# Two-group cross-attention: reordered prologue fills and weight staging, output weights moved into the first body of each group, layer-norm steps regrouped

A Trainium2 kernel in raw Bass, reviewed for correctness before it was run.

## The reference

~~~python
import numpy as np
import jax
import jax.numpy as jnp
def _softmax(x, axis=-1):
    return jax.nn.softmax(x, axis=axis)
def _gelu(x):
    return jax.nn.gelu(x, approximate=True)
def _silu(x):
    return jax.nn.silu(x)
def _sigmoid(x):
    return jax.nn.sigmoid(x)
def _layernorm(x, axis=-1, eps=1e-05):
    m = jnp.mean(x, axis=axis, keepdims=True)
    v = jnp.var(x, axis=axis, keepdims=True)
    return (x - m) / jnp.sqrt(v + eps)
def _scatter_add(tgt, idx, src, axis=0):
    return tgt.at[idx].add(src)
def _segment_sum(src, seg, n):
    return jax.ops.segment_sum(src, seg, n)
kernel_name = 'mk_xattn_seq_d1_seqx_r2_822750'
def setup_inputs(seed: int=0):
    np.random.seed(seed)
    _w = jnp.asarray
    def _rec_inputs():
        import jax
        import jax.numpy as jnp
        _rk = jax.random.key(seed)
        x = -0.0002928 + 1 * jax.random.normal(jax.random.fold_in(_rk, 1), (16, 512, 512), jnp.float32)
        _lenS = 512 - jax.random.randint(jax.random.fold_in(_rk, 7), (16,), 0, max(1, 512 // 4) + 1, jnp.int32)
        _lenS2 = 512 - jax.random.randint(jax.random.fold_in(_rk, 8), (16,), 0, max(1, 512 // 4) + 1, jnp.int32)
        _ctx_1024P = jax.random.normal(jax.random.fold_in(_rk, 11), (16, 16, 512), jnp.float32)
        _ctx_1024c = jax.random.dirichlet(jax.random.fold_in(_rk, 511), 0.3 * jnp.ones((16,), jnp.float32), (16, 512))
        _ctx_1024t = jnp.einsum('bsk,bkd->bsd', _ctx_1024c, _ctx_1024P)
        _ctx_1024t = _ctx_1024t * jax.lax.rsqrt(jnp.mean(jnp.square(_ctx_1024t)) + 1e-12) * 0.953939
        ctx_1024 = -1.39393e-06 + 0.999914 * (_ctx_1024t + 0.3 * jax.random.normal(jax.random.fold_in(_rk, 611), (16, 512, 512), jnp.float32))
        _validS = jnp.arange(512)[None, :] < _lenS[:, None]
        _validS2 = jnp.arange(512)[None, :] < _lenS2[:, None]
        _causal = jnp.tril(jnp.ones((512, 512), dtype=bool))
        mask_Bx1xSxS2_fk1 = jnp.where(jnp.broadcast_to(_validS2[:, None, None, :], (16, 1, 512, 512)), 1.0, 0.0).astype(jnp.float32)
        return (x, ctx_1024, mask_Bx1xSxS2_fk1)
    x, ctx_1024, mask_Bx1xSxS2_fk1 = _rec_inputs()
    def _L0_xattn_setup():
        import jax, jax.numpy as jnp
        import numpy as np
        B, S, D = (2, 1024, 512)
        H, DH = (16, 64)
        LN_EPS = 1e-05
        key = jax.random.key(seed)
        ks = jax.random.split(key, 12)
        scale = 1.0 / np.sqrt(D)
        inp = {'q': jax.random.normal(ks[0], (B, S, D), jnp.float32), 'k': jax.random.normal(ks[1], (B, S, D), jnp.float32), 'v': jax.random.normal(ks[2], (B, S, D), jnp.float32), 'mask': (jax.random.uniform(ks[3], (B, 1, S, S)) < 0.9).astype(jnp.float32), 'Wq': jax.random.normal(ks[4], (D, H * DH), jnp.float32) * scale, 'bq': jnp.zeros((H * DH,), jnp.float32), 'Wk': jax.random.normal(ks[5], (D, H * DH), jnp.float32) * scale, 'bk': jnp.zeros((H * DH,), jnp.float32), 'Wv': jax.random.normal(ks[6], (D, H * DH), jnp.float32) * scale, 'bv': jnp.zeros((H * DH,), jnp.float32), 'Wo': jax.random.normal(ks[7], (H * DH, D), jnp.float32) * scale, 'bo': jnp.zeros((D,), jnp.float32), 'gamma': jnp.ones((D,), jnp.float32), 'beta': jnp.zeros((D,), jnp.float32)}
        return inp
    _L0_xattn_all = _L0_xattn_setup()
    _L0_xattn_in = {k: v for k, v in _L0_xattn_all.items() if k in ('Wq', 'bq', 'Wk', 'bk', 'Wv', 'bv', 'Wo', 'bo', 'gamma', 'beta')}
    del _L0_xattn_all
    return {'x': x, 'ctx_1024': ctx_1024, 'mask_Bx1xSxS2_fk1': mask_Bx1xSxS2_fk1, 'L0_xattn_Wq': _L0_xattn_in['Wq'], 'L0_xattn_bq': _L0_xattn_in['bq'], 'L0_xattn_Wk': _L0_xattn_in['Wk'], 'L0_xattn_bk': _L0_xattn_in['bk'], 'L0_xattn_Wv': _L0_xattn_in['Wv'], 'L0_xattn_bv': _L0_xattn_in['bv'], 'L0_xattn_Wo': _L0_xattn_in['Wo'], 'L0_xattn_bo': _L0_xattn_in['bo'], 'L0_xattn_gamma': _L0_xattn_in['gamma'], 'L0_xattn_beta': _L0_xattn_in['beta']}
def reference(x, ctx_1024, mask_Bx1xSxS2_fk1, L0_xattn_Wq, L0_xattn_bq, L0_xattn_Wk, L0_xattn_bk, L0_xattn_Wv, L0_xattn_bv, L0_xattn_Wo, L0_xattn_bo, L0_xattn_gamma, L0_xattn_beta):
    import jax
    import jax.numpy as jnp
    def _L0_xattn_ref(q, k, v, mask, Wq, bq, Wk, bk, Wv, bv, Wo, bo, gamma, beta):
        import jax, jax.numpy as jnp
        import numpy as np
        B, S, D = (2, 1024, 512)
        H, DH = (16, 64)
        LN_EPS = 1e-05
        b, s, _ = q.shape
        Q = (q @ Wq + bq).reshape(b, s, H, DH).transpose(0, 2, 1, 3)
        K = (k @ Wk + bk).reshape(b, s, H, DH).transpose(0, 2, 1, 3)
        V = (v @ Wv + bv).reshape(b, s, H, DH).transpose(0, 2, 1, 3)
        scores = jnp.einsum('bhqd,bhkd->bhqk', Q, K) / jnp.sqrt(jnp.float32(DH))
        scores = scores * mask
        attn = jax.nn.softmax(scores, axis=-1)
        ctx = jnp.einsum('bhqk,bhkd->bhqd', attn, V)
        ctx = ctx.transpose(0, 2, 1, 3).reshape(b, s, H * DH)
        out = ctx @ Wo + bo
        x = q + out
        mu = jnp.mean(x, axis=-1, keepdims=True)
        var = jnp.var(x, axis=-1, keepdims=True)
        return (x - mu) * jax.lax.rsqrt(var + LN_EPS) * gamma + beta
    x = _L0_xattn_ref(x, ctx_1024, ctx_1024, mask_Bx1xSxS2_fk1, L0_xattn_Wq, L0_xattn_bq, L0_xattn_Wk, L0_xattn_bk, L0_xattn_Wv, L0_xattn_bv, L0_xattn_Wo, L0_xattn_bo, L0_xattn_gamma, L0_xattn_beta)
    return x
_drawn_inputs = setup_inputs
def setup_inputs(seed=0):
    import zlib
    import numpy as np
    out = dict(_drawn_inputs(seed))
    spreads = {'L0_xattn_bq': (0.0, 0.35),
     'L0_xattn_bk': (0.0, 2.0),
     'L0_xattn_bv': (0.0, 0.1),
     'L0_xattn_bo': (0.0, 0.1),
     'L0_xattn_gamma': (1.0, 0.2),
     'L0_xattn_beta': (0.0, 0.1)}
    factors = {}
    for name, (base, spread) in spreads.items():
        noise = np.random.default_rng([zlib.crc32(name.encode()), seed]).standard_normal(out[name].shape)
        drawn = base * np.exp(spread * noise) if base else spread * noise
        out[name] = jnp.asarray(drawn.astype(out[name].dtype))
    for name, factor in factors.items():
        out[name] = (out[name] * factor).astype(out[name].dtype)
    return out
~~~

## The kernel before

This version passed the check below.

Parts that the change does not touch are left out, as marked.

~~~python
from contextlib import ExitStack
import concourse.bass as bass
from concourse import mybir
F32 = mybir.dt.float32
F32R = mybir.dt.float32r
ALU = mybir.AluOpType
ACT = mybir.ActivationFunctionType
P = 128
B, S, D = 16, 512, 512
H, DH = 16, 64
GROUPS = 2
GH = H // GROUPS
GW = GH * DH
PAIRS = GH // 2
QT, KT, DT = S // P, S // P, D // P
SCORE_SCALE = 1.0 / 8.0
LN_EPS = 1e-05
RAW_SLOTS = 4
ROW_TILES = QT + KT
SPLIT_TILES = ROW_TILES + KT
LAST = GROUPS * B - 1
DMA = 16
SCORE_BANKS, PT_BANKS, CTX_BANKS = 2, 2, 1
FILL_PARTS = {"Q": DT, "K": DT, "V": DT, "O": PAIRS, "X": 1, "C": 1}
FILL_BANKS = 3
FILL_BANK = dict(zip(
    "O0 O1 O2 Q2 K2 O3 Q3 X0 K3 X1 X2 X3 C0 C1 Q0 C2 C3 K0 V0 Q1 K1 V1 V2 V3".split(),
    (1, 2, 0, 2, 1, 0, 2, 1, 0, 2, 1, 0, 2, 1, 0, 2, 1, 2, 0, 1, 2, 1, 2, 0)))
def whole(*names):
    return [(name[0], int(name[1]), part) for name in names for part in range(FILL_PARTS[name[0]])]
def some(name, *parts):
    return [(name[0], int(name[1]), part) for part in parts]
SCHEDULE = [
    (some("O0", 0, 1, 2) + some("O1", 0, 1, 2) + some("O2", 0) + some("O0", 3) + some("O1", 3) + some("O2", 1),
     (1, 2, 2, 2, 1, 1, 1, 0)),
    (some("O2", 2, 3) + whole("Q2", "K2"), (2, 2, 2, 2, 1, 1, 0, 0)),
    (whole("O3", "Q3"), (1, 2, 2, 2, 1, 0, 0, 0)),
    (whole("X0", "K3", "X1", "X2", "X3", "C0"), (2, 2, 2, 1, 0, 1, 1, 0)),
    (whole("C1", "Q0", "C2", "C3"), (2, 2, 1, 1, 0, 1, 0, 0)),
    (whole("K0") + some("V0", 0, 1, 2), (1, 2, 2, 2, 0, 0, 0, 0)),
    (whole("Q1", "K1"), (1, 2, 2, 2, 1, 0, 0, 0)),
    (some("V1", 0, 1, 2) + some("V2", 0, 1, 2) + some("V0", 3) + some("V1", 3) + some("V3", 0, 1) + some("V2", 3) +
     some("V3", 2, 3), (1, 2, 2, 1, 1, 3, 2, 1)),
]
PARTS = {}
for _slot, (_parts, _counts) in enumerate(SCHEDULE):
    assert sum(_counts) == len(_parts)
    for _step, _count in enumerate(_counts):
        PARTS[_slot, _step], _parts = _parts[:_count], _parts[_count:]
LN_STEPS = {
    (1, 4): ("stats", 0), (1, 6): ("stats", 1), (2, 0): ("aggregate", 0), (2, 1): ("stats", 2), (2, 2): ("aggregate", 1),
    (2, 5): ("center", 0), (2, 6): ("stats", 3), (2, 7): ("center", 1), (3, 0): ("aggregate", 2),
    (3, 1): ("aggregate", 3), (5, 5): ("center", 2), (5, 6): ("center", 3),
    (7, 0): ("scale", 0), (7, 1): ("scale", 1), (7, 2): ("scale", 2), (7, 3): ("scale", 3)}
def fills_for(slot, step, start, end, turn):
    return sorted((f for at in range(8) for f in fills(slot, at, start, end) if turn(f[0], at) == step),
                  key=lambda f: f[0] in "QK")
def scalar_turn(kind, at):
    return at + 1 if kind in "QK" and at < 3 else at
def vector_turn(kind, at):
    if kind in "QK":
        return min(max(4, at + 1), 7)
    return at + 1 if at == 0 or (kind == "O" and 4 <= at < 7) else at
POOL_SPLITS = {("K", 3): (3, 6), ("Q", 0): (5, 0)}
PROLOGUE_FILLS = [("X", t) for t in range(QT)] + [("Q", 0), ("Q", 1)] + [("C", t) for t in range(KT)] + \
    [("K", 0), ("K", 1)] + [("V", t) for t in range(KT)]
def is_ahead(kind, k):
    return kind in "XCV" or (kind in "KQ" and k < 2)
def parts_of(slot, step, start, end):
    return [p for p in PARTS[slot, step] if not (p[0] == "O" and start) and not (is_ahead(p[0], p[1]) and end)]
def fills(slot, step, start, end):
    return [(kind, k) for kind, k, part in parts_of(slot, step, start, end) if part == FILL_PARTS[kind] - 1]
WEIGHT_ORDER = ("qkvo", "vqko")
WEIGHTS_AT = {(1, 7): ("v", 0), (2, 5): ("v", 1), (3, 0): ("q", 0), (3, 5): ("q", 1), (4, 0): ("k", 0), (4, 5): ("k", 1)}
OUT_WEIGHTS_AT = {(4, 4): ("o", 0), (5, 4): ("o", 1)}
def weights_at(g, slot, step, first, last):
    table = WEIGHTS_AT if last and g < GROUPS - 1 else OUT_WEIGHTS_AT if first and g > 0 else {}
    return [table[slot, step]] if (slot, step) in table else []
def weight_no(g, w, half):
    return 8 * g + 2 * WEIGHT_ORDER[g].index(w) + half + 1
def cross_attention(nc, x, c, mask, wq, bq, wk, bk, wv, bv, wo, bo, gamma, beta, out):
    ctx = ExitStack()
    with ctx:
        def sb(name, shape, dt=F32):
            return ctx.enter_context(nc.sbuf_tensor(name, shape, dt))
        def ps(name, shape):
            return ctx.enter_context(nc.psum_tensor(name, shape, F32))
        def sem(name):
            return ctx.enter_context(nc.semaphore(name))
        partial = nc.dram_tensor("partial", (B, S, D), F32, kind="Internal").ap()
        w_hi = {w: sb(f"w{w}_hi", [P, DT, GW], F32R) for w in "qkv"}
        w_lo = {w: sb(f"w{w}_lo", [P, DT, GW], F32R) for w in "qkv"}
        w_hi["o"] = sb("wo_hi", [P, PAIRS, D], F32R)
        w_lo["o"] = sb("wo_lo", [P, PAIRS, D], F32R)
        xT = {t: (sb(f"{t}T_hi", [P, DT, S], F32R), sb(f"{t}T_lo", [P, DT, S], F32R)) for t in "cx"}
        q_stack = sb("q_stack", [P, 2, 2, S], F32R)
        k_twice = sb("k_twice", [P, 2, 2, 2, S], F32R)
        v_sb = sb("v_sb", [P, KT, 2 * GW], F32R)
        mask_sb = sb("mask_sb", [P, QT, S])
        acc = sb("acc", [P, QT, D])
        raw = sb("raw", [P, RAW_SLOTS, D])
        probs = sb("probs", [P, 2, QT, S])
        pT_hi = sb("pT_hi", [P, KT, S], F32R)
        pT_lo = sb("pT_lo", [P, KT, S], F32R)
        ctxT_hi = sb("ctxT_hi", [P, PAIRS, S], F32R)
        ctxT_lo = sb("ctxT_lo", [P, PAIRS, S], F32R)
        ctxT = sb("ctxT", [P, S])
        gamma_b, beta_b, bo_b = sb("gamma_b", [P, D]), sb("beta_b", [P, D]), sb("bo_b", [P, D])
        ident = sb("ident", [P, P])
        bias_col = {n: sb(f"b{n}_col", [P, GROUPS * PAIRS]) for n in "qkv"}
        row_max, neg_max = sb("row_max", [P, 2, QT]), sb("neg_max", [P, 2, QT])
        row_sum, inv_sum = sb("row_sum", [P, 2, QT]), sb("inv_sum", [P, 2, QT])
        w_stage = sb("w_stage", [P, DT // 2, GW])
        pair_stage = sb("pair_stage", [P, S])
        stats, moments = sb("stats", [P, QT, 6]), sb("moments", [P, QT, 2])
        eps4, half4 = sb("eps4", [P, QT]), sb("half4", [P, QT])
        var_eps, rstd = sb("var_eps", [P, QT]), sb("rstd", [P, QT])
# ... lines 118 to 164 left out
        def tile_no(n, kind, k):
            return n * SPLIT_TILES + "XCV".index(kind) * KT + k + 1
        def pair_no(n, p):
            return n * PAIRS + p + 1
# ... lines 169 to 183 left out
        def batch_of(it, kind, k):
            if kind == "O":
                return it - 1
            return it + 1 if is_ahead(kind, k) else it
        def weight_place(g, w, half):
            no = weight_no(g, w, half)
# ... lines 190 to 192 left out
            return w_stage[:, :, :], w_in[4], (no - weight_no(0, "v", 1)) * DMA
        def group_of(g, kind, k, first, last):
            if kind == "O":
                return g - first
            return g + (is_ahead(kind, k) and last)
        def batches(eng, body):
            for g in range(GROUPS):
                body(g, 0, True, False)
                with eng.Fori(1, B - 1) as b:
# ... lines 202 to 207 left out
        def head_at(it, h):
            if h < GH:
                return it, h
            return (None, None) if isinstance(it, int) and it == LAST else (it + 1, h - GH)
        def columns_of(kind, half, tile):
            return xT[kind.lower()][half][:, :, tile * P:(tile + 1) * P]
        def v_part(tile, half):
            view = v_sb[:, tile, :].rearrange("p (j a e) -> p j a e", a=4, e=DH)
            return view[:, :, 1:3, :] if half else view[:, :, 0:4:3, :]
        block = ctx.enter_context(nc.Block())
        @block.sync
        def _(sp):
            def load_raw(n, b, j):
                if not (isinstance(n, int) and n * ROW_TILES + j < RAW_SLOTS):
                    sp.wait_ge(x_ready, n * ROW_TILES + j - RAW_SLOTS + 1)
                src, t = (x, j) if j < QT else (c, j - QT)
                sp.dma_start(raw[:, j % RAW_SLOTS, :], src[b, t * P:(t + 1) * P, :]).then_inc(
                    raw_in[j % RAW_SLOTS], DMA)
            def duplicate_keys(n, p):
                sp.wait_ge(*pair_split(n, "K", p))
                for ab, (a, z) in ((0, (slice(0, DH), slice(DH, P))), (1, (slice(DH, P), slice(0, DH)))):
# ... lines 229 to 239 left out
            def store(g, it, b, q):
                if g == 0:
                    sp.wait_ge(acc_added, out_no(it, q))
                else:
                    sp.wait_ge(normed, (it - B) * QT + q + 1)
                dst = (partial, out)[g]
                sp.dma_start(dst[b, q * P:(q + 1) * P, :], acc[:, q, :]).then_inc(stored[q], DMA)
            def load_weight(g, w, half):
                no = weight_no(g, w, half)
                if g == 0 and w == "v":
                    sp.wait_ge(w_split, no - 4)
                elif weight_no(g, w, half) > weight_no(0, "o", 0):
                    sp.wait_ge(w_split, no - 1)
                cols = slice(g * GW, (g + 1) * GW)
                src = wo[cols, :] if w == "o" else {"q": wq, "k": wk, "v": wv}[w][:, cols]
                src = src.rearrange("(j p) n -> p j n", p=P)[:, 2 * half:2 * half + 2, :]
                place, arrived, _ = weight_place(g, w, half)
                sp.dma_start(place, src).then_inc(arrived, DMA)
            def prologue():
                for j in range(QT):
                    load_raw(0, 0, j)
                load_weight(0, "q", 0)
                load_weight(0, "q", 1)
                load_weight(0, "k", 0)
                load_weight(0, "k", 1)
                for j in range(QT, ROW_TILES):
                    load_raw(0, 0, j)
                load_weight(0, "v", 0)
                load_weight(0, "v", 1)
                for q in range(QT):
                    load_mask(0, 0, q)
                load_weight(0, "o", 0)
                duplicate_keys(0, 0)
                duplicate_keys(0, 1)
                for dst, vec in ((bo_b, bo), (gamma_b, gamma), (beta_b, beta)):
                    sp.dma_start(dst[:, :], vec.partition_broadcast(P)).then_inc(rows_in, DMA)
                load_weight(0, "o", 1)
            def body(g, b, first, last):
                it = b + g * B
                start, end = g == 0 and first, g == GROUPS - 1 and last
                next_b = 0 if last else b + 1
                new_weights = last and not end
                def renew_acc():
                    if not start:
                        for q in range(QT):
                            store(g - first, it - 1, B - 1 if first else b - 1, q)
                    for q in range(QT):
                        load_acc(g, it, b, q)
                if not end:
                    for j in range(RAW_SLOTS):
                        load_raw(it + 1, next_b, j)
                if new_weights:
                    load_weight(g + 1, "v", 0)
                duplicate_keys(it, 2)
                if new_weights:
                    load_weight(g + 1, "v", 1)
                if g == 0:
                    renew_acc()
                if new_weights:
                    load_weight(g + 1, "q", 0)
                if not end:
                    for j in range(RAW_SLOTS, RAW_SLOTS + 2):
                        load_raw(it + 1, next_b, j)
                duplicate_keys(it, 3)
                if not end:
                    for j in range(RAW_SLOTS + 2, ROW_TILES):
                        load_raw(it + 1, next_b, j)
                if new_weights:
                    for w, half in (("q", 1), ("k", 0), ("k", 1)):
                        load_weight(g + 1, w, half)
                if first and g > 0:
                    for half in range(2):
                        load_weight(g, "o", half)
                if not end:
                    duplicate_keys(it + 1, 0)
                    for q in range(QT):
                        load_mask(it + 1, next_b, q)
                    duplicate_keys(it + 1, 1)
                if g == 1:
                    renew_acc()
            prologue()
            batches(sp, body)
            for q in range(QT):
                store(GROUPS - 1, LAST, B - 1, q)
            for q in range(QT):
                sp.wait_ge(stored[q], GROUPS * B * DMA)
        @block.tensor
        def _(pe):
            def three_products(bank, lhs, rhs, tile, is_first, is_last):
                nc.tensor.matmul(bank, lhs(0, tile), rhs(0, tile), start=is_first, stop=False)
                nc.tensor.matmul(bank, lhs(1, tile), rhs(0, tile), start=False, stop=False)
                return nc.tensor.matmul(bank, lhs(0, tile), rhs(1, tile), start=False, stop=is_last)
            def fill(n, kind, k, part, free):
                is_first, is_last = part == 0, part == FILL_PARTS[kind] - 1
                if is_first and free is not None:
                    pe.wait_ge(*free)
                if kind in "QKVO" and k == 0 and is_first and isinstance(n, int):
                    pe.wait_ge(w_split, weight_no(n // B, kind.lower(), 1))
                bank = fill_ps[:, FILL_BANK[f"{kind}{k}"], :]
                if kind in "XC":
                    j = k if kind == "X" else QT + k
                    pe.wait_ge(raw_in[j % RAW_SLOTS], (n * (ROW_TILES // RAW_SLOTS) + j // RAW_SLOTS + 1) * DMA)
                    for t in range(DT):
# ... lines 343 to 345 left out
                elif kind in "KQ":
                    if k == 0 and is_first:
                        pe.wait_ge(tile_lo, tile_no(n, "X" if kind == "Q" else "C", KT - 1))
                    w = kind.lower()
                    act = xT["x" if kind == "Q" else "c"]
                    mm = three_products(bank, lambda a, t: (w_hi, w_lo)[a][w][:, t, k * P:(k + 1) * P],
                                        lambda r, t: act[r][:, t, :], part, is_first, is_last)
                    if is_last:
                        mm.then_inc(qk_ready[kind], 1)
                elif kind == "V":
                    mm = three_products(bank, lambda a, t: xT["c"][a][:, t, k * P:(k + 1) * P],
                                        lambda r, t: (w_hi, w_lo)[r]["v"][:, t, :], part, is_first, is_last)
                    if is_last:
                        mm.then_inc(v_ready, 1)
                else:
                    if k == 0:
                        pe.wait_ge(ctx_split, n * PAIRS + part + 1)
                    mm = three_products(bank, lambda a, t: (ctxT_hi, ctxT_lo)[a][:, t, k * P:(k + 1) * P],
                                        lambda r, t: (w_hi, w_lo)[r]["o"][:, t, :], part, is_first, is_last)
                    if is_last:
                        mm.then_inc(out_ready, 1)
            def scores(n, h, q):
                par, ab = (h // 2) % 2, h % 2
                if q == 0:
# ... lines 370 to 372 left out
                bank = score_ps[:, q % SCORE_BANKS, :]
                qs = q_stack[:, par, ab, q * P:(q + 1) * P]
                nc.tensor.matmul(bank, qs, k_twice[:, par, ab, 0, :], start=True, stop=False)
                nc.tensor.matmul(bank, qs, k_twice[:, par, ab, 1, :], start=False, stop=True).then_inc(s_ready, 1)
            def transposes(it, h, t):
                if t == 0:
                    pe.wait_ge(p_ready, (it * GH + h + 1) * QT)
                pe.wait_ge(pT_split, (it * GH + h) * KT + t + 1)
                for q in range(QT):
                    mm = nc.tensor.transpose(pT_ps[:, t % PT_BANKS, q * P:(q + 1) * P],
                                             probs[:, h % 2, q, t * P:(t + 1) * P], ident[:, :])
                mm.then_inc(t_ready, 1)
            def values(it, h, t):
                if h == 0 and t == 0:
                    pe.wait_ge(tile_lo, tile_no(it, "V", KT - 1))
                if t == 0:
                    pe.wait_ge(ctx_added, it * GH + h + 1)
                pe.wait_ge(pT_split, (it * GH + h) * KT + t + 1 + PT_BANKS)
                v = v_sb[:, t, h * P:(h + 1) * P]
                nc.tensor.matmul(ctx_ps[:, :], v, pT_hi[:, t, :], start=(t == 0), stop=False)
                mm = nc.tensor.matmul(ctx_ps[:, :], v, pT_lo[:, t, :], start=False, stop=(t == KT - 1))
                if t == KT - 1:
                    mm.then_inc(pv_ready, 1)
            users = {}
            def prologue():
                pe.wait_ge(consts_set, 4)
                for kind, k in PROLOGUE_FILLS:
                    bank = FILL_BANK[f"{kind}{k}"]
                    for part in range(FILL_PARTS[kind]):
                        fill(0, kind, k, part, users.get(bank))
                    users[bank] = fill_read(0, kind, k)
                for h in range(2):
                    for q in range(QT):
                        scores(0, h, q)
            def body(g, b, first, last):
                it = b + g * B
                start, end = g == 0 and first, g == GROUPS - 1 and last
                users.clear()
                users.update((FILL_BANK[f"V{t}"], fill_read(it, "V", t)) for t in range(KT))
                for slot in range(GH):
                    for step in range(8):
                        if step < 4:
                            transposes(it, slot, step)
                        else:
                            values(it, slot, step - 4)
                            n, h = head_at(it, slot + 2)
                            if n is not None:
                                scores(n, h, step - 4)
                        for kind, k, part in parts_of(slot, step, start, end):
                            n = batch_of(it, kind, k)
                            bank = FILL_BANK[f"{kind}{k}"]
                            fill(n, kind, k, part, users[bank])
                            if part == FILL_PARTS[kind] - 1:
                                users[bank] = fill_read(n, kind, k)
            prologue()
            batches(pe, body)
            for q in range(QT):
                bank = FILL_BANK[f"O{q}"]
                for part in range(FILL_PARTS["O"]):
                    fill(LAST, "O", q, part, users[bank])
                users[bank] = fill_read(LAST, "O", q)
        @block.scalar
        def _(act):
            def round_weight(g, w, half):
                place, arrived, value = weight_place(g, w, half)
                act.wait_ge(arrived, value)
# ... lines 439 to 441 left out
            def evacuate(g, n, kind, k):
                bank = fill_ps[:, FILL_BANK[f"{kind}{k}"], :]
                if kind in "XC":
                    act.wait_ge(x_ready, n * ROW_TILES + (k if kind == "X" else QT + k) + 1)
                    nc.scalar.activation(columns_of(kind, 0, k), bank.rearrange("p (t s) -> p t s", t=DT),
                                         ACT.Copy).then_inc(tile_hi, 1)
                elif kind == "V":
                    act.wait_ge(v_ready, n * KT + k + 1)
                    nc.scalar.activation(v_part(k, 0), bank.rearrange("p (j a e) -> p j a e", a=2, e=DH),
                                         ACT.Copy).then_inc(tile_hi, 1)
                elif kind in "KQ":
                    act.wait_ge(qk_ready[kind], pair_no(n, k))
                    col = g * PAIRS + k
                    for ab, part in ((0, slice(0, DH)), (1, slice(DH, P))):
                        dst = k_twice[part, k % 2, ab, 0, :] if kind == "K" else q_stack[part, k % 2, ab, :]
                        last = nc.scalar.activation(dst, bank[part, :], ACT.Identity,
                                                    bias=bias_col[kind.lower()][part, col:col + 1])
                    if (kind, k) in POOL_SPLITS:
                        if kind == "K":
                            act.wait_ge(*pair_split(n, "Q", 0))
                        elif not (isinstance(n, int) and n == 0):
                            act.wait_ge(*pair_split(n - 1, "K", 3))
                        last = nc.scalar.activation(pair_stage[:, :], bank, ACT.Identity,
                                                    bias=bias_col[kind.lower()][:, col:col + 1])
                    last.then_inc(qk_hi[kind], 1)
            def exponentials(n, h, half):
                act.wait_ge(max_negated, (n * GH + h) * 2 + half + 1)
                for q in (2 * half, 2 * half + 1):
                    nc.scalar.activation(probs[:, h % 2, q, :], probs[:, h % 2, q, :], ACT.Exp,
                                         bias=neg_max[:, h % 2, q:q + 1],
                                         accum_out=row_sum[:, h % 2, q:q + 1]).then_inc(exp_done, 1)
            def transposed_hi(it, h, t):
                act.wait_ge(t_ready, (it * GH + h) * KT + t + 1)
                nc.scalar.activation(pT_hi[:, t, :], pT_ps[:, t % PT_BANKS, :], ACT.Copy).then_inc(pT_hi_done, 1)
            def cross(it, h):
                act.wait_ge(pv_ready, it * GH + h + 1)
                if h % 2 == 0 and not (isinstance(it, int) and it == 0 and h == 0):
                    act.wait_ge(ctx_split, it * PAIRS + h // 2)
                dst, src = (slice(0, DH), slice(DH, P)) if h % 2 == 0 else (slice(DH, P), slice(0, DH))
                nc.scalar.activation(ctxT[dst, :], ctx_ps[src, :], ACT.Copy).then_inc(ctx_crossed, 1)
            def prologue():
                for n, vec in (("q", bq), ("k", bk), ("v", bv)):
                    with nc.allow_non_contiguous_dma(reason="once, 1024 values to columns"):
                        act.dma_start(bias_col[n][:, :], vec.rearrange("(j p) -> p j", p=P)).then_inc(bias_in, DMA)
                for kind, k in PROLOGUE_FILLS:
                    if k == 0 and kind in "QKV":
                        for half in range(2):
                            round_weight(0, kind.lower(), half)
                    if (kind, k) == ("Q", 0):
                        act.wait_ge(bias_in, 3 * DMA)
                    evacuate(0, 0, kind, k)
                exponentials(0, 0, 0)
                exponentials(0, 0, 1)
                exponentials(0, 1, 0)
                for half in range(2):
                    round_weight(0, "o", half)
            def body(g, b, first, last):
                it = b + g * B
                start, end = g == 0 and first, g == GROUPS - 1 and last
                for slot in range(GH):
                    for step in range(8):
                        if step < 4:
                            transposed_hi(it, slot, step)
                        if step == 0 and slot > 0:
                            cross(it, slot - 1)
                        for at, ahead, half in ((1, 1, 1), (7, 2, 0)):
                            n, h = head_at(it, slot + ahead)
                            if step == at and n is not None:
                                exponentials(n, h, half)
                        for kind, k in fills_for(slot, step, start, end, scalar_turn):
                            evacuate(group_of(g, kind, k, first, last), batch_of(it, kind, k), kind, k)
                        for w, half in weights_at(g, slot, step, first, last):
                            round_weight(g + last, w, half)
                cross(it, GH - 1)
            prologue()
            batches(act, body)
        @block.vector
        def _(dve):
            nc.vector.sem_inc(masked, SCORE_BANKS)
            nc.vector.sem_inc(pT_split, PT_BANKS)
            nc.vector.sem_inc(ctx_added, CTX_BANKS)
            def split_weight(g, w, half):
                dve.wait_ge(w_rounded, weight_no(g, w, half))
                part = slice(2 * half, 2 * half + 2)
                nc.vector.tensor_tensor(w_lo[w][:, part, :], weight_place(g, w, half)[0], w_hi[w][:, part, :],
                                        ALU.subtract).then_inc(w_split, 1)
            def mask_and_max(n, h, q):
                if h == 0:
                    dve.wait_ge(mask_in[q], (n + 1) * DMA)
                wait_alone(dve, s_ready, (n * GH + h) * QT + q + 1)
                nc.vector.tensor_tensor_reduce(
                    out=probs[:, h % 2, q, :], in0=score_ps[:, q % SCORE_BANKS, :], in1=mask_sb[:, q, :],
                    scale=SCORE_SCALE, scalar=-3.0e38, op0=ALU.mult, op1=ALU.max,
                    accum_out=row_max[:, h % 2, q:q + 1]).then_inc(masked, 1)
            def invert_sums(n, h, half):
                dve.wait_ge(exp_done, (n * GH + h) * QT + 2 * half + 2)
                cols = slice(2 * half, 2 * half + 2)
                nc.vector.reciprocal(inv_sum[:, h % 2, cols], row_sum[:, h % 2, cols]).then_inc(sum_inverted, 1)
            def transposed_lo(it, h, t):
                dve.wait_ge(pT_hi_done, (it * GH + h) * KT + t + 1)
                nc.vector.tensor_tensor(pT_lo[:, t, :], pT_ps[:, t % PT_BANKS, :], pT_hi[:, t, :],
                                        ALU.subtract).then_inc(pT_split, 1)
            def add_context(g, it, h):
                dve.wait_ge(ctx_crossed, it * GH + h + 1)
                part = slice(0, DH) if h % 2 == 0 else slice(DH, P)
                col = g * PAIRS + h // 2
                nc.vector.scalar_tensor_tensor(
                    out=ctxT[part, :], in0=ctx_ps[part, :], scalar=bias_col["v"][part, col:col + 1],
                    in1=ctxT[part, :], op0=ALU.add, op1=ALU.add).then_inc(ctx_added, 1)
            def evacuate(g, n, kind, k):
# ... lines 552 to 554 left out
                elif kind in "KQ":
                    dve.wait_ge(qk_hi[kind], pair_no(n, k))
                    col = g * PAIRS + k
                    for ab, part, other in ((0, slice(0, DH), slice(DH, P)), (1, slice(DH, P), slice(0, DH))):
                        hi = k_twice[part, k % 2, ab, 0, :] if kind == "K" else q_stack[part, k % 2, ab, :]
                        lo = k_twice[part, k % 2, ab, 1, :] if kind == "K" else q_stack[other, k % 2, ab, :]
                        last = nc.vector.scalar_tensor_tensor(
                            out=lo, in0=bank[part, :], scalar=bias_col[kind.lower()][part, col:col + 1], in1=hi,
                            op0=ALU.add, op1=ALU.subtract)
                    last.then_inc(qk_lo[kind], 1)
                elif kind in "XC":
                    dve.wait_ge(tile_hi, tile_no(n, kind, k))
                    nc.vector.tensor_tensor(columns_of(kind, 1, k), bank.rearrange("p (t s) -> p t s", t=DT),
                                            columns_of(kind, 0, k), ALU.subtract).then_inc(tile_lo, 1)
                elif kind == "V":
                    dve.wait_ge(tile_hi, tile_no(n, kind, k))
                    nc.vector.tensor_tensor(v_part(k, 1), bank.rearrange("p (j a e) -> p j a e", a=2, e=DH),
                                            v_part(k, 0), ALU.subtract).then_inc(tile_lo, 1)
                elif kind == "O":
                    dve.wait_ge(out_ready, out_no(n, k))
                    dve.wait_ge(acc_in[k], (n + 1) * DMA)
                    if g == 0:
                        dve.wait_ge(bo_added, n * QT + k + 1)
                    nc.vector.tensor_tensor(acc[:, k, :], bank, acc[:, k, :], ALU.add).then_inc(acc_added, 1)
            def layer_norm(it, operation, q):
                n = it - B
                if operation == "stats":
                    dve.wait_ge(acc_added, out_no(it, q))
                    nc.vector.bn_stats(stats[:, q, :], acc[:, q, :]).then_inc(stats_done, 1)
                elif operation == "aggregate":
                    wait_alone(dve, stats_done, n * QT + q + 1)
                    nc.vector.bn_aggr(moments[:, q, :], stats[:, q, :]).then_inc(moments_done, 1)
                elif operation == "center":
                    dve.wait_ge(moments_done, n * QT + q + 1)
                    nc.vector.scalar_tensor_tensor(
                        out=acc[:, q, :], in0=acc[:, q, :], scalar=moments[:, q, 0:1], in1=gamma_b[:, :],
                        op0=ALU.subtract, op1=ALU.mult).then_inc(centered, 1)
                else:
                    dve.wait_ge(rstd_done, n + 1)
                    dve.wait_ge(centered, n * QT + q + 1)
                    nc.vector.scalar_tensor_tensor(
                        out=acc[:, q, :], in0=acc[:, q, :], scalar=rstd[:, q:q + 1], in1=beta_b[:, :],
                        op0=ALU.mult, op1=ALU.add).then_inc(normed, 1)
            def prologue():
                for kind, k in PROLOGUE_FILLS:
                    if k == 0 and kind in "QKV":
                        for half in range(2):
                            split_weight(0, kind.lower(), half)
                    if (kind, k) == ("Q", 0):
                        dve.wait_ge(bias_in, 3 * DMA)
                    evacuate(0, 0, kind, k)
                for h in range(2):
                    for q in range(QT):
                        mask_and_max(0, h, q)
                    if h == 0:
                        invert_sums(0, 0, 0)
                        invert_sums(0, 0, 1)
                for half in range(2):
                    split_weight(0, "o", half)
                dve.wait_ge(rows_in, 3 * DMA)
            def body(g, b, first, last):
                it = b + g * B
                start, end = g == 0 and first, g == GROUPS - 1 and last
                for slot in range(GH):
                    for step in range(8):
                        if step < 4:
                            transposed_lo(it, slot, step)
                        elif head_at(it, slot + 2)[0] is not None:
                            mask_and_max(*head_at(it, slot + 2), step - 4)
                        if step == 1 and slot > 0:
                            add_context(g, it, slot - 1)
                        n, h = head_at(it, slot + 1)
                        if n is not None and step in (1, 2):
                            invert_sums(n, h, step - 1)
                        for kind, k in fills_for(slot, step, start, end, vector_turn):
                            evacuate(group_of(g, kind, k, first, last), batch_of(it, kind, k), kind, k)
                        for w, half in weights_at(g, slot, step, first, last):
                            split_weight(g + last, w, half)
                        if g == 1 and not first and (slot, step) in LN_STEPS:
                            layer_norm(it - 1, *LN_STEPS[slot, step])
                add_context(g, it, GH - 1)
            prologue()
            batches(dve, body)
            for q in range(QT):
                evacuate(GROUPS - 1, LAST, "O", q)
            for operation in ("stats", "aggregate", "center", "scale"):
                for q in range(QT):
                    layer_norm(LAST, operation, q)
        @block.gpsimd
        def _(pool):
# ... lines 645 to 650 left out
            def split_pair(n, kind, k):
# ... lines 652 to 656 left out
                for ab, part, other in ((0, slice(0, DH), slice(DH, P)), (1, slice(DH, P), slice(0, DH))):
                    hi = k_twice[part, k % 2, ab, 0, :] if kind == "K" else q_stack[part, k % 2, ab, :]
                    lo = k_twice[part, k % 2, ab, 1, :] if kind == "K" else q_stack[other, k % 2, ab, :]
                    nc.gpsimd.tensor_tensor(lo, pair_stage[part, :], hi, ALU.subtract).then_inc(qk_lo_pool[kind], 1)
                    wait_alone(pool, qk_lo_pool[kind], 2 * n + ab + 1)
# ... lines 662 to 690 left out
            def prologue():
# ... lines 692 to 697 left out
                pool.wait_ge(rows_in, 3 * DMA)
            def body(g, b, first, last):
                it = b + g * B
                start, end = g == 0 and first, g == GROUPS - 1 and last
                for slot in range(GH):
                    for step in range(8):
# ... lines 704 to 715 left out
                        if g == 0 and (slot, step) in ((4, 0), (6, 0), (7, 0), (7, 2)):
                            add_bo(it, ((4, 0), (6, 0), (7, 0), (7, 2)).index((slot, step)))
                        if g == 1 and not first and slot == 4 and step == 0:
                            inverse_deviation(it - 1)
            prologue()
# ... lines 721 to 723 left out
_INS = ['x', 'ctx_1024', 'mask_Bx1xSxS2_fk1', 'L0_xattn_Wq', 'L0_xattn_bq', 'L0_xattn_Wk', 'L0_xattn_bk',
        'L0_xattn_Wv', 'L0_xattn_bv', 'L0_xattn_Wo', 'L0_xattn_bo', 'L0_xattn_gamma', 'L0_xattn_beta']
def kernel(**inputs):
# ... lines 727 to 732 left out
    for name in _INS:
        a = _np.ascontiguousarray(inputs[name])
        arrays[f"in_{name}"] = a
        args.append(nc.dram_tensor(f"in_{name}", a.shape, _mybir.dt.from_np(a.dtype), kind="ExternalInput").ap())
    args.append(nc.dram_tensor("out_0", (B, S, D), F32, kind="ExternalOutput").ap())
# ... lines 738 to 741 left out
~~~

## The change

The edit shortens the start of the kernel and smooths the change from head group 0 to head group 1. In the prologue all row tiles are transposed before the projections, weights are rounded one stage ahead of their use, and the first two heads' scores are interleaved with the V fills. The output-projection weights leave the prologue and are loaded in the first body of each group, while the next group's q, k and v weights are staged earlier in the last body of group 0. The layer-norm centering moves to later, emptier vector steps.

~~~diff
--- before.py
+++ after.py
@@ -48,10 +48,10 @@
     for _step, _count in enumerate(_counts):
         PARTS[_slot, _step], _parts = _parts[:_count], _parts[_count:]
 LN_STEPS = {
     (1, 4): ("stats", 0), (1, 6): ("stats", 1), (2, 0): ("aggregate", 0), (2, 1): ("stats", 2), (2, 2): ("aggregate", 1),
-    (2, 5): ("center", 0), (2, 6): ("stats", 3), (2, 7): ("center", 1), (3, 0): ("aggregate", 2),
-    (3, 1): ("aggregate", 3), (5, 5): ("center", 2), (5, 6): ("center", 3),
+    (2, 5): ("aggregate", 2), (2, 6): ("stats", 3), (3, 0): ("aggregate", 3),
+    (5, 5): ("center", 0), (5, 6): ("center", 1), (6, 6): ("center", 2), (6, 7): ("center", 3),
     (7, 0): ("scale", 0), (7, 1): ("scale", 1), (7, 2): ("scale", 2), (7, 3): ("scale", 3)}
 def fills_for(slot, step, start, end, turn):
     return sorted((f for at in range(8) for f in fills(slot, at, start, end) if turn(f[0], at) == step),
                   key=lambda f: f[0] in "QK")
@@ -61,21 +61,22 @@
     if kind in "QK":
         return min(max(4, at + 1), 7)
     return at + 1 if at == 0 or (kind == "O" and 4 <= at < 7) else at
 POOL_SPLITS = {("K", 3): (3, 6), ("Q", 0): (5, 0)}
-PROLOGUE_FILLS = [("X", t) for t in range(QT)] + [("Q", 0), ("Q", 1)] + [("C", t) for t in range(KT)] + \
-    [("K", 0), ("K", 1)] + [("V", t) for t in range(KT)]
+PROLOGUE_FILLS = [("X", t) for t in range(QT)] + [("C", t) for t in range(KT)] + \
+    [("Q", 0), ("K", 0), ("Q", 1), ("K", 1)] + [("V", t) for t in range(KT)]
+PROLOGUE_WEIGHTS = {("C", 0): "q", ("Q", 0): "k", ("K", 0): "v"}
 def is_ahead(kind, k):
     return kind in "XCV" or (kind in "KQ" and k < 2)
 def parts_of(slot, step, start, end):
     return [p for p in PARTS[slot, step] if not (p[0] == "O" and start) and not (is_ahead(p[0], p[1]) and end)]
 def fills(slot, step, start, end):
     return [(kind, k) for kind, k, part in parts_of(slot, step, start, end) if part == FILL_PARTS[kind] - 1]
 WEIGHT_ORDER = ("qkvo", "vqko")
-WEIGHTS_AT = {(1, 7): ("v", 0), (2, 5): ("v", 1), (3, 0): ("q", 0), (3, 5): ("q", 1), (4, 0): ("k", 0), (4, 5): ("k", 1)}
+WEIGHTS_AT = {(0, 6): ("v", 0), (1, 4): ("v", 1), (2, 6): ("q", 0), (3, 3): ("q", 1), (3, 7): ("k", 0), (4, 4): ("k", 1)}
 OUT_WEIGHTS_AT = {(4, 4): ("o", 0), (5, 4): ("o", 1)}
 def weights_at(g, slot, step, first, last):
-    table = WEIGHTS_AT if last and g < GROUPS - 1 else OUT_WEIGHTS_AT if first and g > 0 else {}
+    table = WEIGHTS_AT if last and g < GROUPS - 1 else OUT_WEIGHTS_AT if first else {}
     return [table[slot, step]] if (slot, step) in table else []
 def weight_no(g, w, half):
     return 8 * g + 2 * WEIGHT_ORDER[g].index(w) + half + 1
 def cross_attention(nc, x, c, mask, wq, bq, wk, bk, wv, bv, wo, bo, gamma, beta, out):
@@ -267,14 +268,12 @@
                 load_weight(0, "v", 0)
                 load_weight(0, "v", 1)
                 for q in range(QT):
                     load_mask(0, 0, q)
-                load_weight(0, "o", 0)
                 duplicate_keys(0, 0)
                 duplicate_keys(0, 1)
                 for dst, vec in ((bo_b, bo), (gamma_b, gamma), (beta_b, beta)):
                     sp.dma_start(dst[:, :], vec.partition_broadcast(P)).then_inc(rows_in, DMA)
-                load_weight(0, "o", 1)
             def body(g, b, first, last):
                 it = b + g * B
                 start, end = g == 0 and first, g == GROUPS - 1 and last
                 next_b = 0 if last else b + 1
@@ -289,26 +288,28 @@
                     for j in range(RAW_SLOTS):
                         load_raw(it + 1, next_b, j)
                 if new_weights:
                     load_weight(g + 1, "v", 0)
+                    load_weight(g + 1, "v", 1)
                 duplicate_keys(it, 2)
                 if new_weights:
-                    load_weight(g + 1, "v", 1)
+                    load_weight(g + 1, "q", 0)
                 if g == 0:
                     renew_acc()
                 if new_weights:
-                    load_weight(g + 1, "q", 0)
+                    load_weight(g + 1, "q", 1)
                 if not end:
                     for j in range(RAW_SLOTS, RAW_SLOTS + 2):
                         load_raw(it + 1, next_b, j)
-                duplicate_keys(it, 3)
+                if new_weights:
+                    load_weight(g + 1, "k", 0)
                 if not end:
                     for j in range(RAW_SLOTS + 2, ROW_TILES):
                         load_raw(it + 1, next_b, j)
                 if new_weights:
-                    for w, half in (("q", 1), ("k", 0), ("k", 1)):
-                        load_weight(g + 1, w, half)
-                if first and g > 0:
+                    load_weight(g + 1, "k", 1)
+                duplicate_keys(it, 3)
+                if first:
                     for half in range(2):
                         load_weight(g, "o", half)
                 if not end:
                     duplicate_keys(it + 1, 0)
@@ -400,11 +401,11 @@
                     bank = FILL_BANK[f"{kind}{k}"]
                     for part in range(FILL_PARTS[kind]):
                         fill(0, kind, k, part, users.get(bank))
                     users[bank] = fill_read(0, kind, k)
-                for h in range(2):
-                    for q in range(QT):
-                        scores(0, h, q)
+                    if (kind, k) in (("V", 1), ("V", 3)):
+                        for q in range(QT):
+                            scores(0, k // 2, q)
             def body(g, b, first, last):
                 it = b + g * B
                 start, end = g == 0 and first, g == GROUPS - 1 and last
                 users.clear()
@@ -483,19 +484,17 @@
                 for n, vec in (("q", bq), ("k", bk), ("v", bv)):
                     with nc.allow_non_contiguous_dma(reason="once, 1024 values to columns"):
                         act.dma_start(bias_col[n][:, :], vec.rearrange("(j p) -> p j", p=P)).then_inc(bias_in, DMA)
                 for kind, k in PROLOGUE_FILLS:
-                    if k == 0 and kind in "QKV":
+                    if (kind, k) in PROLOGUE_WEIGHTS:
                         for half in range(2):
-                            round_weight(0, kind.lower(), half)
+                            round_weight(0, PROLOGUE_WEIGHTS[kind, k], half)
                     if (kind, k) == ("Q", 0):
                         act.wait_ge(bias_in, 3 * DMA)
                     evacuate(0, 0, kind, k)
                 exponentials(0, 0, 0)
                 exponentials(0, 0, 1)
                 exponentials(0, 1, 0)
-                for half in range(2):
-                    round_weight(0, "o", half)
             def body(g, b, first, last):
                 it = b + g * B
                 start, end = g == 0 and first, g == GROUPS - 1 and last
                 for slot in range(GH):
@@ -596,22 +595,19 @@
                         out=acc[:, q, :], in0=acc[:, q, :], scalar=rstd[:, q:q + 1], in1=beta_b[:, :],
                         op0=ALU.mult, op1=ALU.add).then_inc(normed, 1)
             def prologue():
                 for kind, k in PROLOGUE_FILLS:
-                    if k == 0 and kind in "QKV":
+                    if (kind, k) in PROLOGUE_WEIGHTS:
                         for half in range(2):
-                            split_weight(0, kind.lower(), half)
+                            split_weight(0, PROLOGUE_WEIGHTS[kind, k], half)
                     if (kind, k) == ("Q", 0):
                         dve.wait_ge(bias_in, 3 * DMA)
                     evacuate(0, 0, kind, k)
-                for h in range(2):
-                    for q in range(QT):
-                        mask_and_max(0, h, q)
-                    if h == 0:
-                        invert_sums(0, 0, 0)
-                        invert_sums(0, 0, 1)
-                for half in range(2):
-                    split_weight(0, "o", half)
+                    if (kind, k) in (("V", 1), ("V", 3)):
+                        for q in range(QT):
+                            mask_and_max(0, k // 2, q)
+                invert_sums(0, 0, 0)
+                invert_sums(0, 0, 1)
                 dve.wait_ge(rows_in, 3 * DMA)
             def body(g, b, first, last):
                 it = b + g * B
                 start, end = g == 0 and first, g == GROUPS - 1 and last
~~~

## The check

The check is the build for the chip, then a run in the instruction-level simulator with its race detector on. The run must end, and the outputs must be finite and agree with the reference within bounds. The ways it can end:

A. it passes
B. a data race: two accesses to the same memory (SBUF, PSUM or DRAM) that nothing orders, a PSUM bank conflict among them
C. a semaphore race: a wait that different increments can meet, or an increment or clear that is not ordered with a wait and can change what the wait sees
D. deadlock or hang: instructions wait on each other for ever, whether the build finds the cycle, the simulator stops, or the run times out
E. NaN or inf turns up in an output or on the way
F. wrong values: finite, but they differ from the reference by more than the check allows
G. a read of memory that was never written or still holds another tile's data, or an access out of bounds
H. the build refuses the kernel: no space, an operand or instruction that the hardware rules do not allow, or a check of the builder such as low-precision accumulation
I. the chip stops the program with an error

## The review, before the run

**Weight numbering and `w_stage`.** The numbers are q 1-2, k 3-4, v 5-6, o 7-8, then v 9-10, q 11-12, k 13-14, o 15-16.
- `PROLOGUE_WEIGHTS` makes ScalarE and VectorE process q before C0, k before Q0 and v before K0, so `w_rounded` and `w_split` still rise in number order.
- The sync queue issues 7, 8 in body 0, 9 to 14 in body 15 and 15, 16 in body 16. Each load after 7 waits for `w_split` at `no - 1`, so `w_stage` and `w_in[4]` never hold two transfers. Load 7 needs no wait because it is the first user.

**Overwriting live weights in body 15.**
- v at (0,6): the V fills of batch 15 ended in the previous trip. ScalarE has already waited for `t_ready` of this trip's head 0.
- q at (2,6): Q3 ends on TensorE at (2,4). ScalarE's Q3 evacuation at (2,4) waits for `qk_ready`.
- k at (3,7): K3 ends at (3,2) and is evacuated at (3,3).
- The low halves follow, because `split_weight` waits for `w_rounded`.

**Sync queue order in body 15, for a cycle.**
- v1 waits for the split at (0,6), q0 for (1,4), q1 for (2,6), k0 for (3,3) and k1 for (3,7).
- `duplicate_keys(it, 3)` now stands behind k1. Its first user is `scores(it, 6, 0)` at (4,4), after (3,7), so there is no cycle.
- Raw tiles 6 and 7 wait for X2 at (3,3) and X3 at (3,5). Neither needs those keys.
- Q0 at (4,0) needs `w_split` 12, reached at (3,3). K0 at (5,0) needs 14, reached at (4,4).

**Output weights for group 0: the place deserving least trust.** In the first `Fori` trip `n` is symbolic, so `isinstance(n, int)` skips the `w_split` wait before O0 reads `wo`.
- The splits are at (4,4) and (5,4) of body 0.
- TensorE's `transposes(0, 7, 3)` waits for `pT_split` 32, which with two credits means 30 real splits. The thirtieth is issued at (7,1), after (5,4) on the in-order VectorE queue, and that split itself waited for ScalarE.
- Group 1 already relied on the same chain in the version that passed.
- In body 0, o1 holds the sync queue until the split at (4,4). What follows it is the next batch's keys and masks, first needed at slot 6.

**Prologue PSUM banks.** The new order uses banks X 1,2,1,0; C 2,1,2,1; Q0 0; K0 2; Q1 1; K1 2; V 0,1,2,0. `users.get(bank)` gives each fill its true previous reader. The final users are V3, V1 and V2, as `users.update` assumes in the body.

**Prologue scores.** TensorE and VectorE both insert head 0 after V1 and head 1 after V3.
- Scores need Q0, K0 and `duplicate_keys(0, 0)`. The key copy depends on K0's split, which precedes V on VectorE.
- `scores(0, 0, 2)` needs a score bank back from `mask_and_max(0, 0, 0)`, and VectorE reaches that without V2.
- `invert_sums` now follows head 1's masks, which use the other parity of `probs`, so no cycle arises.
- The early weight staging buffer is in omitted lines. If it is `probs`, V0 waits for `w_split` 6 before the first score, so all its readers have finished.

**Layer norm.**
- Stats, aggregates and centers each still run in order 0 to 3, so the counts `n * QT + q + 1` hold.
- O2 is added at (1,1) and O3 at (2,2), before stats 2 at (2,1) and stats 3 at (2,6). Aggregate 2 at (2,5) needs three stats and has them; aggregate 3 at (3,0) needs four.
- All aggregates precede `inverse_deviation` at slot 4.
- Centers end at (6,7), before the scales at (7,0) to (7,3), which wait for `centered`. The store still waits for `normed`.
- `moments` is rewritten only in the next trip, after the scale has waited for `rstd_done`.

**Shapes, space, numerics.** No operand, dtype or allocation changes, and the arithmetic per element is the same.

The remaining doubt is the omitted wait lines, chiefly those of `scores` and the GpSimd prologue.

A 90%, B 4%, C 1%, D 3%, E 0.3%, F 1%, G 0.4%, H 0.2%, I 0.1%

Forecast: A

## The result

The version passed the check.

## An earlier try

An earlier version of this change deadlocked:

~~~text
DeadlockException: Deadlock detected!
simulate(): machine quiescent with 38 timeline(s) still parked — deadlock:
  core 0 I-2450: parked on DeviceAcquire { device: Engine { engine: PE, component: WAIT_STAGE }, role: OTHER, parts: DeviceParts { mask: 65535, mode: 0 } }
  core 0 I-2450: parked on SemWait { wait: SyncWait { sync_type: semaphore, id: 143, ant_name: Some("masked"), wait_mode: sem_ge_imm, wait_value: Some(496), wait_reg: None }, receive_overhead_ns: 29 }
  core 0 I-2451: parked on DeviceAcquire { device: Engine { engine: PE, component: WAIT_STAGE }, role: OTHER, parts: DeviceParts { mask: 65535, mode: 0 } }
  core 0 I-2453: parked on DeviceAcquire { device: Engine { engine: PE, component: WAIT_STAGE }, role: OTHER, parts: DeviceParts { mask: 65535, mode: 0 } }
  core 0 I-300: parked on SemWait { wait: SyncWait { sync_type: semaphore, id: 135, ant_name: Some("K_lo"), wait_mode: sem_ge_imm, wait_value: Some(48), wait_reg: None }, receive_overhead_ns: 0 }
  core 0 I-5676: parked on SemWait { wait: SyncWait { sync_type: semaphore, id: 107, ant_name: Some("w_in4"), wait_mode: sem_ge_imm, wait_value: Some(64), wait_reg: None }, receive_overhead_ns: 8 }
[cut]
~~~

From that version to this one:

~~~diff
--- before.py
+++ after.py
@@ -283,21 +283,21 @@
                         for q in range(QT):
                             store(g - first, it - 1, B - 1 if first else b - 1, q)
                     for q in range(QT):
                         load_acc(g, it, b, q)
                 if not end:
                     for j in range(RAW_SLOTS):
                         load_raw(it + 1, next_b, j)
                 if new_weights:
                     load_weight(g + 1, "v", 0)
+                    load_weight(g + 1, "v", 1)
                 duplicate_keys(it, 2)
                 if new_weights:
-                    load_weight(g + 1, "v", 1)
                     load_weight(g + 1, "q", 0)
                 if g == 0:
                     renew_acc()
                 if new_weights:
                     load_weight(g + 1, "q", 1)
                 if not end:
                     for j in range(RAW_SLOTS, RAW_SLOTS + 2):
                         load_raw(it + 1, next_b, j)
                 if new_weights:
~~~

## Which parts matter

Each of these was run through the same check:

- the change without its part at lines 74 to 271 (from `WEIGHTS_AT = {(1, 7): ("v", 0), (2, 5): ("v", 1), (3, 0): ("q", 0), (3`) of the kernel before: deadlocked ("DeadlockException: Deadlock detected! / simulate(): machine quiescent with 21 timeline(s) still parked — deadlock: /   core 0 I-114: parked on SemWait { wait: SyncWait { sync_type: semaphore, id: 109, ant_name: Some("w_split"), wait_mode: sem_ge_imm, wait_value: Some(7), wait_reg: None }, receive_overhead_ns: 0 }")
- the change without its part at lines 276 to 299 (from `load_weight(0, "o", 1)`) of the kernel before: deadlocked ("DeadlockException: Deadlock detected! / simulate(): machine quiescent with 31 timeline(s) still parked — deadlock: /   core 0 I-5124: parked on SemWait { wait: SyncWait { sync_type: semaphore, id: 130, ant_name: Some("Q_ready"), wait_mode: sem_ge_imm, wait_value: Some(4), wait_reg: None }, receive_overhead_ns: 8 }")

## Why

**Weight loads against the key copies in the last body of group 0.** This is the riskiest place, and the earlier try decides it. There the sync queue ran `load_weight(g + 1, "v", 0)`, then `duplicate_keys(it, 2)`, then `load_weight(g + 1, "v", 1)`, where `duplicate_keys` starts with `sp.wait_ge(*pair_split(n, "K", p))`.

`WEIGHTS_AT` now puts `("v", 1)` at (1,4). K2's last part falls at (1,5). ScalarE takes it at (1,5) and VectorE at (1,6), because `vector_turn` gives min(max(4, 6), 7).

- ScalarE: the rounding of v1 at (1,4) stands before K2's high half at (1,5).
- VectorE: the split of v1 at (1,4) stands before K2's low half at (1,6).
- Sync: the wait for K2's low half stands before the load of v1.

ScalarE therefore waits for the load, the load stands behind the key wait, and the key wait needs work that stands behind ScalarE's own wait.

The numbers agree. `w_in4` 64 is (10 - 6) * 16, which is v1 of group 1, loaded only in body 15. `K_lo` 48 is 16 batches times the three pairs not sent to GpSimd. The value 495 of `masked` also fits a VectorE stopped at (1,4): 15 * 32 + 12 + 1 masks plus two credits, one short of the 496 on which TensorE is parked. TensorE is a victim there.

The present order loads v1 before `duplicate_keys(it, 2)`. Its own wait is `w_split` 9, the split at (0,6), which needs nothing from K2. q0 stays behind the K2 copy, but it is rounded only at (2,6), after (1,6).

**Later loads in the same body.** q1 follows `renew_acc`, whose last store waits for O3's addition at (2,2); q1 is rounded at (3,3). k0 follows raw tiles 4 and 5, which need X0 and X1 at (3,0) and (3,2); it is rounded at (3,7). k1 follows raw tile 7, which needs X3 at (3,5); it is rounded at (4,4). `duplicate_keys(it, 3)` comes next, in time for head 6 at (4,4).

**Output weights of group 0.** Load and consumer had to move together, and both part runs show it.

- Without lines 74 to 271, `weights_at` gives nothing in the first body of group 0, so no seventh split comes there. The sync queue's load of o1 in body 0 waits for `w_split` 7, the value the run printed.
- Without lines 276 to 299, o1 stays in the sync prologue and waits for `w_split` 7. The o0 load that feeds split 7 stands behind it in the same queue. `duplicate_keys(0, 2)` is never reached, so TensorE cannot pass head 4's first scores at (2,4), which stand before Q3's last part. ScalarE then waits for `Q_ready` 4, the value printed. This chain is derived; the printed line shows only its end.

**First use of `wo`.** In the first `Fori` trip `isinstance(n, int)` skips TensorE's `w_split` wait. `transposes(0, 7, 3)` needs `pT_split` 32, which is 30 real splits; the thirtieth is at (7,1), after the weight split at (5,4). `values(0, 7, 3)` needs 34, which is 32 real splits. An output weight split at (7,3) or later would stand behind the thirty-second split and lose this cover; not run.

**Overwriting live weights.** v at (0,6) follows ScalarE's wait on `t_ready` for this trip. q at (2,6) follows Q3's evacuation at (2,4), and k at (3,7) follows K3's at (3,3). Placing one before its evacuation would expose the weights; not run.

**Not settled.** No run isolates the prologue order or the layer-norm steps. They rest on the full pass and on the counts: stats, aggregates and centers each keep the order 0 to 3, and every center precedes its scale.

## On a chip

The first `Fori` trip reads `wo` with no `w_split` wait and leans on VectorE finishing its queue in order; the Trainium skill's PSUM page calls that queue strict FIFO, which supports the order of issue but does not by itself say that the earlier write has landed, and no chip run is shown. Whether the new order is faster, which is what the change is for, is left open too; nothing shown measures it.

## The review in hindsight

The forecast was right. The step that carries most weight is the account of the output weights: it found the skipped `w_split` wait, counted 30 real splits and placed the thirtieth at (7,1), after (5,4).

There is one real gap. Under "Sync queue order in body 15, for a cycle" the review says "v1 waits for the split at (0,6), q0 for (1,4), q1 for (2,6), k0 for (3,3) and k1 for (3,7)." That lists only each load's own semaphore wait. A load also waits for everything ahead of it in the queue, and the review placed `duplicate_keys(it, 3)` but never `duplicate_keys(it, 2)` or `renew_acc`.

The earlier try deadlocked exactly at `duplicate_keys(it, 2)`. The check was available in `SCHEDULE` and `vector_turn`: K2 is split at (1,6), later than v1's rounding at (1,4), so v1 has to be loaded ahead of that copy, as it now is.

## What to carry to other kernels

When a staged load's consumer moves earlier, check every wait that stands ahead of the load on its issuing queue as well as the load's own semaphore. Write down where each of those waits is met, and confirm that none is met by work standing behind the consumer. When a load moves between prologue and loop body, move its rounding and split in the same edit: both runs with part of such a move left out deadlocked. The wait that a deadlock report prints may be several steps from the cause, so place each parked instruction in its queue first.
